# A change to a kernel

A Trainium2 kernel in raw Bass. Each change is traced through the code before it is run; then its result is given, and at the end why.

## The inputs

From the reference program:

~~~python
kernel_name = 'mk_audio_tower_d1_tok_audfeat1024_r4_4cb25a'
~~~

The reference program's inputs, by name, type and shape:

~~~text
x: float32 [32, 375, 256]
L0_tok_Wv: float32 [256, 256]
L0_tok_bv: float32 [256]
L0_tok_Wo: float32 [256, 256]
L0_tok_bo: float32 [256]
L0_tok_decay_w: float32 [32]
L0_attn_wq: float32 [256, 256]
L0_attn_bq: float32 [256]
L0_attn_wk: float32 [256, 256]
L0_attn_bk: float32 [256]
L0_attn_wv: float32 [256, 256]
L0_attn_bv: float32 [256]
L0_attn_wo: float32 [256, 256]
L0_attn_bo: float32 [256]
L0_ffn_router_w: float32 [256, 16]
L0_ffn_wg_r: float32 [16, 256, 64]
L0_ffn_wu_r: float32 [16, 256, 64]
L0_ffn_wd_r: float32 [16, 64, 256]
L0_ffn_wg_s: float32 [2, 256, 128]
L0_ffn_wu_s: float32 [2, 256, 128]
L0_ffn_wd_s: float32 [2, 128, 256]
~~~

## The kernel

This version passes the check below. Parts that the changes do not touch are left out, as marked.

~~~python
from contextlib import ExitStack
import concourse.bass as bass
from concourse import mybir
F32 = mybir.dt.float32
F32R = mybir.dt.float32r
BF16 = mybir.dt.bfloat16
I32 = mybir.dt.int32
U32 = mybir.dt.uint32
ALU = mybir.AluOpType
ACT = mybir.ActivationFunctionType
AX = mybir.AxisListType
P = 128
BANK = 512
EPS = 1e-5
MASKED = -3.0e38
# ... lines 16 to 19 left out
        self.S = self.S_in + 1
# ... lines 21 to 23 left out
        self.NT = -(-self.S // P)
        self.T = [min(P, self.S - P * t) for t in range(self.NT)]
# ... lines 26 to 36 left out
def wait_alone(eng, semaphore, value, passed):
    eng.wait_ge(semaphore, value)
    eng.sem_inc(passed, 1)
class SharedWeights:
# ... lines 41 to 49 left out
    def load(self, eng):
        for k in range(2):
            for dst, src in ((self.gate, self.wg_s), (self.up, self.wu_s)):
                eng.dma_start(dst[:, k, :, :], src.rearrange("n (k p) m -> k p n m", k=2)[k])\
# ... lines 54 to 56 left out
def attention_phase(nc, sem, sh, front, experts, h2_dram, x_sorted, y_sorted, pages_cleared,
                    x, tok_Wv, tok_bv, tok_Wo, tok_bo, decay_w, wq, bq, wk, bk, wv, bv, wo, bo):
    S, D, NT, T, B = sh.S, sh.D, sh.NT, sh.T, sh.B
    BAND = P + sh.TAPS
    GROUPS, UNITS = 4, 7
    CUT = [S - P * t for t in range(NT)]
# ... lines 63 to 67 left out
    with ExitStack() as ctx:
        def sb(name, shape, dt=F32):
            return ctx.enter_context(nc.sbuf_tensor(name, shape, dt))
        bank = [ctx.enter_context(nc.psum_tensor(f"bank{i}", [P, BANK], F32)) for i in range(8)]
        bank_max, bank_exp = bank[0:3], bank[3:5]
        bank_pv = bank[5]
        bank_dense = bank[6:8]
# ... lines 75 to 80 stand in the diff
        FILL = sh.PAGES * sh.PAGE * D // (B * P * 2)
        zeros = sb("zeros", [P, FILL])
        w_mix = [sb(f"w_mix_{s}", [P, 2, D], F32R) for s in ("hi", "lo")]
        w_q = [sb(f"w_q_{s}", [P, 2, D], F32R) for s in ("hi", "lo")]
        w_k = [sb(f"w_k_{s}", [P, 2, D], F32R) for s in ("hi", "lo")]
        w_v = [sb(f"w_v_{s}", [P, 2, D], F32R) for s in ("hi", "lo")]
# ... lines 87 to 90 left out
        bias_q = sb("bias_q", [P, 2])
        bias_k = sb("bias_k", [P, 2])
        x_in = [sb(f"x_in{p}", [P, NT, D]) for p in range(2)]
        q_flat, k_flat, mixed, *nT = front
# ... lines 95 to 105 left out
        k_rows = [sb(f"k_rows{p}", [P, 8, S], F32R) for p in range(2)]
# ... lines 107 to 111 left out
        attn_of = [sb(f"attn_of_{e}", [P, S]) for e in ("even", "odd")]
        sum_of = [sb(f"sum_of_{e}", [P, S]) for e in ("even", "odd")]
        attn_raw = sb("attn_raw", [P, S])
        sums_swapped = sb("sums_swapped", [P, S])
        sums = sb("sums", [P, S])
        recip = sb("recip", [P, S])
        attnT = [sb(f"attnT_{s}", [P, 2, S], F32R) for s in ("hi", "lo")]
        passed_dve, passed_pool, passed_sp = (sem(f"passed_{e}") for e in ("dve", "pool", "sp"))
# ... lines 120 to 131 left out
        rstd_done = sem("rstd_done")
        scaled_done = sem("row_scaled_done")
        shift_done = sem("row_shift_done")
        normed_done = sem("normed_done")
        resid_done = sem("resid_done")
# ... lines 137 to 142 stand in the diff
        exp_done = sem("exp_done")
        probs_masked = sem("probs_masked")
        pv_done = sem("pv_done")
        even_kept = sem("even_kept")
        odd_kept = sem("odd_kept")
# ... lines 148 to 172 left out
        one = resid[0][0:1, 2, 0:1]
# ... lines 174 to 178 left out
        with nc.Block() as block:
# ... lines 180 to 184 left out
            idents = sem("idents")
# ... lines 186 to 225 left out
            def _(eng):
# ... lines 227 to 231 left out
                eng.affine_select(out=ident[:, :], in_=ident[:, :], compare_op=ALU.not_equal, fill=1.0,
                                  base=0, pattern=[[-1, P]], channel_multiplier=1).then_inc(idents, 1)
                for c in range(2):
                    rows = slice(64 * c, 64 * c + 64)
                    eng.wait_ge(idents, 1 + 4 * c)
                    for h in range(2):
                        eng.affine_select(out=own_row[rows, h, :], in_=own_row[rows, h, :],
                                          compare_op=ALU.not_equal, fill=1.0, base=64 * h, pattern=[[-1, P]],
                                          channel_multiplier=1).then_inc(idents, 1)
# ... lines 241 to 246 stand in the diff
                eng.memset(moments[:, :, :], 1.0)
                eng.memset(neg_max[:, :, :, :], 0.0)
                for h in range(2):
                    eng.memset(max_parts[h][:, :, :].bitcast(F32), 0.0)
            @block.tensor
            def _(eng):
# ... lines 253 to 275 left out
            def _(eng):
# ... lines 277 to 301 left out
                for n, scale in (("wq", sh.HD ** -0.5), ("wk", 1.0)):
                    for e in range(2):
                        for h in range(2):
                            for k in range(2):
                                dst = perm[n][:, k, 128 * e + 64 * h:128 * e + 64 * h + 64]
                                src = raw[n][:, k, 128 * h:128 * h + 128].rearrange("p (j e f) -> p j e f", j=4, e=2)
                                eng.tensor_scalar(dst.rearrange("p (f j) -> p j f", j=4), src[:, :, e, :],
                                                  scale, None, ALU.mult)
                            dst = bias_perm[n][:, 128 * e + 64 * h:128 * e + 64 * h + 64]
                            src = bias_row[n][:, 128 * h:128 * h + 128].rearrange("p (j e f) -> p j e f", j=4, e=2)
# ... lines 312 to 327 left out
        class Step:
# ... lines 329 to 340 left out
            def names(b):
                mix, front, maxima, attend, finish = (0 <= b + d < B for d in (3, 2, 1, 0, -1))
# ... lines 343 to 345 left out
            def at(self, stage_shift, per, c):
                return (self.b + stage_shift) * per + c + self.i * (2 * per)
# ... lines 348 to 373 left out
        MAX_UNITS = [(0, (0, 1, 2, 3)), (1, (0, 1)), (1, (2, 3)), (2, (0,)), (2, (1,)), (2, (2,)), (2, (3,))]
        EXP_UNITS = [(2, (0, 1, 2, 3)), (1, (0, 1)), (1, (2, 3)), (0, (0,)), (0, (1,)), (0, (2,)), (0, (3,))]
# ... lines 376 to 378 left out
        def max_bank(n):
            return bank_max[1 if n == LAST_UNIT else n % 3]
        def units_since_same_bank(n):
            return {0: 4, 1: 2, 2: 4, LAST_UNIT: 2}.get(n, 3)
        with nc.Block() as block:
            @block.tensor
            def _(eng):
# ... lines 386 to 404 left out
                def conv(st, j):
                    if j == 0:
                        eng.wait_ge(x_loaded[(st.b + 1) % 2], st.turn(3, 32, 32))
                    ps = open_bank(st, f"conv{j}")
                    xs = x_in[(st.b + 1) % 2]
                    for t in range(NT):
                        n = min(BAND, S - t * P)
                        kk = sh.T_in[t]
                        last = eng.matmul(ps[:, t * P:t * P + n], xs[0:kk, t, j * P:(j + 1) * P],
                                          band[0:kk, 0:n], start=(t == 0), stop=(t == NT - 1),
                                          skip_group_check=True)
                    close(last)
# ... lines 417 to 428 left out
                def normed_T(st, j):
                    ps = open_bank(st, f"nT{j}")
                    if j == 0:
                        eng.wait_ge(normed_done, st.at(2, NT, NT))
                    for t in range(NT):
                        last = eng.transpose(ps[:, t * P:t * P + T[t]], normed[0:T[t], t, j * P:(j + 1) * P],
                                             ident[0:T[t], 0:T[t]])
                    close(last)
                def query_key(st, name, j, w):
                    ps = open_bank(st, f"{name}{j}")
                    if name == "q" and j == 0:
                        par, k = st.product("nT1")
                        eng.wait_ge(dense_read, k + 1)
                    src = nT[st.b % 2]
                    close(split_product(ps[:, 0:S], [([w[0][:, k, j * P:(j + 1) * P], w[1][:, k, j * P:(j + 1) * P]],
                                                      [src[0][:, k, :], src[1][:, k, :]]) for k in range(2)]))
                def values(st, n):
                    by_token(st, f"val{n}", [(0, 1), (2,)][n], nT[(st.b + 1) % 2], w_v)
# ... lines 447 to 450 left out
                def open_max(st, g, u):
                    n = g * UNITS + u
                    if u == 0 and g % 2 == 0:
                        eng.wait_ge(rows_loaded[(st.b + 1) % 2][g // 2], st.turn(1, 208, 208))
                    if not (st.b + 1 == 0 and isinstance(st.i, int) and n < 3):
                        eng.wait_ge(max_taken, st.at(1, GROUPS * UNITS, n + 1 - units_since_same_bank(n)))
                def scores_for_max(st, g, u, m):
                    ps = max_bank(g * UNITS + u)
                    t, heads = MAX_UNITS[u]
                    q, k = q_rows[(st.b + 1) % 2], k_rows[(st.b + 1) % 2]
# ... lines 461 to 467 stand in the diff
                def hide_later_keys(g, u):
                    ps = max_bank(g * UNITS + u)
                    t, heads = MAX_UNITS[u]
                    w, d, m = KEYS_OF[t], T[t], len(heads)
                    rows = slice(64 * (g % 2), 64 * (g % 2) + 64)
                    for h in (1, 0):
                        part, first = min(64, d - 64 * h), 64 * h
                        dst = ps[0:d, 0:m * w].rearrange("q (m w) -> q m w", w=w)[:, :, t * P + first:t * P + d]
                        group = slice(rows.start, rows.start + part)
                        eng.matmul(dst, own_row[group, h, 0:d], causal[group, h, 0:m, first:d],
                                   start=(h == 1), stop=False, skip_group_check=True)
                def open_exp(st, g, u):
                    n = g * UNITS + u
                    if u == 0 and g % 2 == 0:
                        eng.wait_ge(max_loaded[st.b % 2][g // 2], st.turn(0, 64, 64))
                    if not (st.b == 0 and isinstance(st.i, int) and n < 2):
                        eng.wait_ge(exp_done, st.at(0, GROUPS * UNITS, n - 1))
                def scores_for_exp(st, g, u, m):
                    ps = bank_exp[(g * UNITS + u) % 2]
                    t, heads = EXP_UNITS[u]
                    q, k = q_rows[st.b % 2], k_rows[st.b % 2]
                    w = CUT[t]
                    c, slot = 1 - g % 2, 4 * (g // 2) + heads[m]
                    last = eng.matmul(ps[0:T[t], m * w:(m + 1) * w],
                                      k[64 * c:64 * c + 64, slot, t * P:t * P + T[t]],
                                      q[64 * c:64 * c + 64, slot, t * P:S],
                                      start=(m == 0), stop=(m == len(heads) - 1), skip_group_check=True)
                    if m == len(heads) - 1:
                        last.then_inc(exp_scores, 1)
# ... lines 497 to 503 stand in the diff
                        if st.maxima and m < len(MAX_UNITS[u][1]):
                            scores_for_max(st, g, u, m)
                        if st.attend and m < len(EXP_UNITS[u][1]):
                            scores_for_exp(st, g, u, m)
                def products_with_values(st, g, shift, t):
# ... lines 509 to 516 left out
                    kk = T[t]
                    for j in range(4):
                        last = eng.matmul(bank_pv[32 * j:32 * j + 32, t * P:S],
# ... lines 520 to 525 left out
                def step(st):
                    for n in range(GROUPS * UNITS):
                        g, u = divmod(n, UNITS)
                        scores(st, g, u)
                        if n in (1, 2) and st.front:
                            hid_rows(st, n - 1)
                        if u == 4:
                            for t in range(NT):
                                if g == 0 and st.finish:
                                    products_with_values(st, 3, -1, t)
                                if g > 0 and st.attend:
                                    products_with_values(st, g - 1, 0, t)
                        if n == 7 and st.maxima:
                            values(st, 0)
# ... lines 540 to 554 stand in the diff
                        eng.wait_ge(w_o_split, 1)
                run_steps(eng, step)
            @block.scalar
            def _(eng):
                def take_hi(st, name, dst, rows=P, bias=None):
                    par, k = st.product(name)
                    eng.wait_ge(dense_done, k + 1)
                    src = bank_dense[par][0:rows, 0:S]
                    if bias is None:
                        ins = eng.activation(dst, src, ACT.Copy)
                    else:
                        ins = eng.activation(dst, src, ACT.Identity, bias=bias)
                    ins.then_inc(dense_hi, 1)
                def normalise(st):
                    eng.wait_ge(shift_done, st.at(2, 1, 1))
                    for t in range(NT):
                        eng.activation(normed[0:T[t], t, :], hid[st.b % 2][0:T[t], t, :], ACT.Identity,
                                       bias=shift_by[0:T[t], t:t + 1], scale=rstd[0:T[t], t:t + 1])\
                            .then_inc(normed_done, 1)
                def keep(st, g, shift):
                    half, e = g // 2, 1 - g % 2
                    if not (isinstance(st.i, int) and st.b + shift == 0 and half == 0):
                        eng.wait_ge(joined, st.at(shift, 2, half))
                    eng.wait_ge(pv_done, st.at(shift, GROUPS, g + 1))
                    eng.activation(sum_of[e][:, :], bank_pv[:, 0:S], ACT.Copy, scale=strip_half[:, 1 - e:2 - e])
                    eng.activation(attn_of[e][:, :], bank_pv[:, 0:S], ACT.Copy, scale=strip_half[:, e:e + 1])\
                        .then_inc(odd_kept if e else even_kept, 1)
                def exps(st, g, u):
                    n = g * UNITS + u
# ... lines 584 to 587 left out
                    eng.wait_ge(exp_scores, st.at(0, GROUPS * UNITS, n + 1))
                    t, heads = EXP_UNITS[u]
                    w = CUT[t]
                    first = heads[0]
                    eng.activation(probs[g % 2][0:T[t], first:first + len(heads), OFF[t]:OFF[t] + w],
                                   bank_exp[n % 2][0:T[t], 0:len(heads) * w].rearrange("k (m w) -> k m w", w=w),
                                   ACT.Exp).then_inc(exp_done, 1)
                def clear_pages(st, rows):
                    cleared = rows.rearrange("r d -> (r d)").rearrange("(b p a c) -> b p a c", b=B, p=P, a=2)
# ... lines 597 to 599 left out
                def first_key_rows(st, half):
                    if half == 0:
                        _, k = st.product("k1")
                        eng.wait_ge(dense_read, k + 1)
                        eng.wait_ge(rows_cleared, 2)
                    for c in range(2):
                        for n, part in enumerate((0, 1, 0)):
                            eng.dma_start(k_rows[0][ROWS[c] + 16 * n:ROWS[c] + 16 * n + 16, 4 * half:4 * half + 4, :]
                                          .bitcast(F32),
                                          k_flat[part][64 * half:64 * half + 64, c, :].bitcast(F32)
                                          ).then_inc(rows_loaded[0][half], 16)
                def step(st):
                    opens = isinstance(st.i, int) and st.b == -2
                    for n in range(GROUPS * UNITS):
                        g, u = divmod(n, UNITS)
                        if opens and n in (20, 27):
# ... lines 616 to 624 stand in the diff
                        if n == 7 and st.front:
# ... lines 626 to 633 stand in the diff
                                    eng.wait_ge(rows_loaded[(st.b + 1) % 2][h], st.turn(1, 208, 208))
# ... lines 635 to 653 stand in the diff
                    eng.wait_ge(dense_hi, st.hi_at + [m for m in HI if m in st.dense].index(name) + 1)
                    src = bank_dense[par][0:rows, 0:S]
                    if bias is None:
                        ins = eng.tensor_tensor(dst, src, hi.bitcast(F32), ALU.subtract)
                    else:
                        ins = eng.scalar_tensor_tensor(out=dst, in0=src, scalar=bias, in1=hi.bitcast(F32),
                                                       op0=ALU.add, op1=ALU.subtract)
# ... lines 661 to 680 stand in the diff
                    eng.wait_ge(max_lo, done)
                    eng.transpose(max_turned[half][:, :, :].rearrange("q t i -> q (t i)").bitcast(F32),
                                  max_parts[half][:, :, :].rearrange("q t i -> q (t i)").bitcast(F32)).then_inc(max_turns, 1)
                def hid_out(st, n):
                    par, k = st.product(f"hid{n}")
                    if n == 0 and not (isinstance(st.i, int) and st.b < 0):
                        eng.wait_ge(resid_done, st.at(0, NT, NT))
                    eng.wait_ge(dense_done, k + 1)
                    for m, t in enumerate([(0, 1), (2,)][n]):
                        last = eng.tensor_tensor(hid[st.b % 2][0:T[t], t, :], bank_dense[par][0:T[t], m * D:(m + 1) * D],
                                                 bias_mix[0:T[t], :], ALU.add)
                    last.then_inc(dense_read, 1)
                def norm_stats(st):
                    _, k = st.product("hid1")
                    eng.wait_ge(dense_read, k + 1)
                    for t in range(NT):
                        eng.bn_stats(stats[0:T[t], t, :], hid[st.b % 2][0:T[t], t, :]).then_inc(s_stats, 1)
                    for t in range(NT):
                        wait_alone(eng, s_stats, st.at(2, NT, t + 1), passed_dve)
                        eng.bn_aggr(moments[0:T[t], t, :], stats[0:T[t], t, :]).then_inc(moments_done, 1)
                def values(st, n):
                    par, k = st.product(f"val{n}")
                    if n == 0 and isinstance(st.i, int) and st.b == -1:
                        eng.wait_ge(val_cleared, 2)
                    eng.wait_ge(dense_done, k + 1)
                    for m, t in enumerate([(0, 1), (2,)][n]):
                        dst = val[(st.b + 1) % 2][0:T[t], t, :, :].rearrange("k a (q f) -> k a q f", q=4)[:, :, 0::3, :]
                        src = bank_dense[par][0:T[t], m * D:(m + 1) * D].rearrange("k (a e f) -> k a e f", e=2, f=16)
                        b = bias_v[0:T[t], :].rearrange("k (a e f) -> k a e f", e=2, f=16)
                        last = eng.tensor_tensor(dst, src, b, ALU.add)
                    last.then_inc(dense_read, 1)
                def out_sum(st, n):
# ... lines 713 to 718 left out
                    for m, t in enumerate([(0, 1), (2,)][n]):
                        last = eng.tensor_tensor(out_rows[(st.b - 1) % 2][0:T[t], t, :],
                                          bank_dense[par][0:T[t], m * D:(m + 1) * D],
                                          resid[(st.b - 1) % 2][0:T[t], t, :], ALU.add)
                    last.then_inc(dense_read, 1)
                def gather_sums(st, half, shift, piece):
                    if piece == 0:
                        wait_alone(eng, joined, st.at(shift, 2, half + 1), passed_dve)
                        eng.stream_shuffle(sums[:, :], sums_swapped[:, :], [(i + 16) % 32 for i in range(32)])\
                            .then_inc(sums_ready, 1)
                    else:
                        if piece == 1:
                            eng.wait_ge(sums_ready, st.at(shift, 2, half + 1))
                        cols = slice((piece - 1) * (S // 4), piece * (S // 4))
                        eng.reciprocal(recip[:, cols], sums[:, cols]).then_inc(recip_done, 1)
# ... lines 734 to 769 stand in the diff
                        if st.mix and n == 27:
# ... lines 771 to 776 stand in the diff
                    .then_inc(w_o_split, 1)
                hi_count = [0]
                FULL_HI = len(HI)
                def counted(st):
                    st.hi_at = hi_count[0] + st.i * (2 * FULL_HI)
# ... lines 782 to 785 left out
            def _(eng):
                def mask(st, g, t):
                    last_unit = (7, 3, 1)[t]
                    wait_alone(eng, exp_done, st.at(0, GROUPS * UNITS, g * UNITS + last_unit), passed_pool)
                    d = T[t]
                    blk = probs[g % 2][0:d, :, OFF[t]:OFF[t] + d]
                    eng.affine_select(out=blk, in_=blk, compare_op=ALU.is_ge, fill=0.0, base=0,
                                      pattern=[[0, 4], [1, d]], channel_multiplier=-1).then_inc(probs_masked, 1)
                def norm_scale(st):
                    wait_alone(eng, moments_done, st.at(2, NT, NT), passed_pool)
                    eng.tensor_scalar(var_eps[:, :], moments[:, :, 1], EPS, None, ALU.add).then_inc(var_done, 1)
# ... lines 797 to 804 left out
                def normalise(st, half, shift):
                    if shift == 0:
                        if st.finish:
# ... lines 808 to 819 left out
                def join(st, half, shift):
# ... lines 821 to 825 left out
                    eng.tensor_tensor(attn_raw[:, :], attn_of[0][:, :], attn_of[1][:, :], ALU.add)
                    eng.tensor_tensor(sums_swapped[:, :], sum_of[0][:, :], sum_of[1][:, :], ALU.add)\
                        .then_inc(joined, 1)
                def residual(st):
                    par = (st.b + 1) % 2
                    eng.wait_ge(dense_read, st.read_before("hid1"))
                    if st.finish:
                        _, k = st.product("out1")
                        eng.wait_ge(dense_read, k + 1)
                    for t in range(NT):
                        eng.tensor_tensor(resid[par][0:T[t], t, :], hid[par][0:T[t], t, :],
                                          bias_o[0:T[t], :], ALU.add).then_inc(resid_done, 1)
# ... lines 838 to 843 left out
                def step(st):
                    if st.front:
# ... lines 846 to 848 left out
                    for g in range(GROUPS):
                        if st.attend:
                            for t in reversed(range(NT)):
                                mask(st, g, t)
                        if g == 0 and st.finish:
                            join(st, 1, -1)
                        if g == 1 and st.finish:
# ... lines 856 to 862 stand in the diff
                run_steps(eng, step)
            @block.sync
            def _(eng):
                def load_x(st):
                    shift = 5
# ... lines 868 to 878 left out
                def rows(st, half, name):
                    par = st.b % 2
                    flat, dst, order = (q_flat, q_rows, (0, 0, 1)) if name == "q" else (k_flat, k_rows, (0, 1, 0))
# ... lines 882 to 886 left out
                    if st.attend and name == "q":
                        eng.wait_ge(exp_done, st.at(0, GROUPS * UNITS, 2 * UNITS * (half + 1)))
                    for c in range(2):
                        for n, part in enumerate(order):
                            eng.dma_start(dst[par][ROWS[c] + 16 * n:ROWS[c] + 16 * n + 16, 4 * half:4 * half + 4, 0:S]
# ... lines 892 to 914 left out
                def store(st):
# ... lines 916 to 922 left out
                    eng.dma_start(h2_dram[n, full:, :], out_rows[par][0:T[-1], NT - 1, :]).then_inc(stored[par], 16)
# ... lines 924 to 954 left out
    def at(self, shift, per=1, c=0):
        return (self.b + shift) * per + c + self.i * (self.unroll * per)
    def turn(self, shift, ring, per, c=0):
        return ((self.b + shift) // ring) * per + c + self.i * (self.unroll // ring * per)
def routing_phase(nc, sem, sh, experts, routed, base, h2_dram, x_sorted, route_dram, page_dram):
    D, E, NS = sh.D, sh.E, sh.NS
    TOKENS = sh.B * sh.S
    TILES = 4
    PAGE = sh.PAGE
    GROUPS = -(-TOKENS // (TILES * P))
    FULL = TOKENS // (TILES * P)
    REST = (TOKENS - FULL * TILES * P) // P
# ... lines 967 to 971 left out
    def group_rows(rows):
        whole = rows[0:FULL * TILES * P, :].rearrange("(g p t) f -> g p t f", p=P, t=TILES)
# ... lines 974 to 981 left out
    with ExitStack() as ctx:
        def sb(name, shape, dt=F32):
            return ctx.enter_context(nc.sbuf_tensor(name, shape, dt))
# ... lines 985 to 990 left out
        earlier = sb("earlier", [P, P], BF16)
# ... lines 992 to 997 left out
        nT = sb("r_normedT", [P, 2, TILES * P])
# ... lines 999 to 1042 left out
        passed_dve, passed_pool, passed_sp = (sem(f"r_passed_{e}") for e in ("dve", "pool", "sp"))
# ... lines 1044 to 1091 left out
        with nc.Block() as block:
            @block.tensor
            def _(eng):
# ... lines 1095 to 1097 left out
                def router(st):
                    src = nT
# ... lines 1100 to 1107 left out
                def split_product(out, w, c, st, shift):
                    n = tiles(st, shift) * P
                    rows = nT_of[(st.b + shift) % 2]
# ... lines 1111 to 1180 left out
            def _(eng):
                eng.wait_ge(experts.loaded, experts.LOADS)
                for parts, whole in ((w_gate, experts.gate), (w_up, experts.up)):
                    eng.activation(parts[0][:, :, :, :], whole[:, :, :, :], ACT.Copy).then_inc(w_hi, 1)
                def normalise(st):
# ... lines 1186 to 1189 left out
                    for t in range(tiles(st, 2)):
                        last = eng.activation(normed[(st.b + 2) % 4][:, t:t + 1, :], rows_of(st, 2, t, 1), ACT.Identity,
                                              bias=shift_by[par][:, t:t + 1], scale=rstd[par][:, t:t + 1])
# ... lines 1193 to 1199 left out
                def tanh_of(st, c):
# ... lines 1201 to 1204 left out
                    eng.activation(tanh[c][:, 0:n], bank_gate[c][:, 0:n], ACT.Tanh, scale=0.5).then_inc(tanh_done, 1)
                def keep_T(st, j):
# ... lines 1207 to 1209 left out
                    eng.activation(nT[:, j, 0:n], bank_T[j][:, 0:n], ACT.Copy).then_inc(nT_done, 1)
# ... lines 1211 to 1231 left out
            def _(eng):
# ... lines 1233 to 1243 left out
                def stats_of(st):
                    if not st.before(3, 1):
                        wait_alone(eng, moments_done, st.at(3), passed_dve)
# ... lines 1247 to 1250 left out
                def moments_of(st):
                    if not st.before(3, 1):
                        eng.wait_ge(shift_done, st.at(3))
                    wait_alone(eng, stats_done, st.at(3, 1, 1), passed_dve)
# ... lines 1255 to 1257 left out
                def gated_of(st, c):
                    n = tiles(st, 0) * P
                    eng.wait_ge(tanh_done, st.at(0, 2, c + 1))
                    eng.scalar_tensor_tensor(out=gated[c][:, 0:n], in0=tanh[c][:, 0:n], scalar=1.0,
                                             in1=bank_gate[c][:, 0:n], op0=ALU.add, op1=ALU.mult).then_inc(gated_done, 1)
# ... lines 1263 to 1270 left out
                def result(st, half):
# ... lines 1272 to 1275 left out
                    rows = rows_of(st, -1, 2 * half, 2).rearrange("p t d -> p (t d)")
# ... lines 1277 to 1279 left out
                def top_values(st):
                    wait_alone(eng, logits_kept, st.at(1, 1, 1), passed_dve)
# ... lines 1282 to 1284 left out
                def top_experts(st):
                    wait_alone(eng, top_step, st.at(1, TOP, 1), passed_dve)
# ... lines 1287 to 1319 left out
                def take_ranks(st):
# ... lines 1321 to 1324 left out
                    eng.tensor_tensor(beyond[:, :], ps_total, spare[:, :], ALU.add).then_inc(state_step, 1)
# ... lines 1326 to 1330 left out
                def count_pages(st, more):
                    state_ready(st, 1 + more)
                    eng.scalar_tensor_tensor(out=new_pages[:, :], in0=beyond[:, :], scalar=float(more * PAGE),
                                             in1=(grows if more == 1 else new_pages)[:, :],
                                             op0=ALU.is_gt, op1=ALU.add).then_inc(state_step, 1)
                def give_pages(st):
                    state_ready(st, 5)
                    eng.tensor_tensor_scan(given[st.b % 2][:, :], ones[:, :], new_pages[:, :],
                                           given[(st.b + 1) % 2][:, E - 1:E], ALU.mult, ALU.add).then_inc(state_step, 1)
                def pass_pages(st, n):
                    state_ready(st, 6)
                    eng.scalar_tensor_tensor(out=passed[:, n, :], in0=given[st.b % 2][:, :], scalar=page_no[:, n:n + 1],
                                             in1=passed[:, n, :], op0=ALU.is_le, op1=ALU.add).then_inc(state_step, 1)
# ... lines 1344 to 1346 left out
                def move_start(st):
                    state_ready(st, 9)
                    eng.scalar_tensor_tensor(out=moved[:, :], in0=new_pages[:, :], scalar=float(-PAGE),
                                             in1=moved_end[:, :], op0=ALU.mult, op1=ALU.add).then_inc(state_step, 1)
                def new_spare(st):
                    eng.wait_ge(slot_step, st.at(0, SLOT, 1))
                    eng.scalar_tensor_tensor(out=spare[:, :], in0=new_pages[:, :], scalar=float(-PAGE),
                                             in1=beyond[:, :], op0=ALU.mult, op1=ALU.add).then_inc(state_step, 1)
                def end_step(st):
                    eng.tensor_tensor(step_end[:, :], grows[:, :], moved_end[:, :], ALU.mult).then_inc(state_step, 1)
                def new_end(st):
                    state_ready(st, 12)
                    eng.wait_ge(slot_step, st.at(0, SLOT, 3))
                    eng.tensor_tensor(page_end[:, :], page_end[:, :], step_end[:, :], ALU.add).then_inc(state_step, 1)
                def beyond_last(st):
# ... lines 1362 to 1364 left out
                    eng.scalar_tensor_tensor(out=over[:, 0:n, :], in0=place[:, 0:n, :], scalar=0.0,
                                             in1=over_tokens(moved, n), op0=ALU.is_ge, op1=ALU.mult).then_inc(slot_step, 1)
# ... lines 1367 to 1382 left out
                def slot_sums(st):
                    n = tiles(st, 0)
                    wait_alone(eng, slot_step, st.at(0, SLOT, 5), passed_dve)
                    eng.tensor_reduce(slot_f[:, 0:n, :], slot_parts[:, 0:n, :, :], AX.X, ALU.add).then_inc(slot_step, 1)
# ... lines 1387 to 1393 left out
                def sum_all(st):
                    n = tiles(st, 0)
                    wait_alone(eng, exps_done, st.at(0, 1, 1), passed_dve)
                    eng.tensor_reduce(all_sum[:, 0:n], exps[st.b % 2][:, 0:n, 0:E], AX.X, ALU.add).then_inc(weight_step, 1)
# ... lines 1398 to 1401 left out
                def divisor(st):
                    n = tiles(st, 0)
                    eng.wait_ge(weight_step, st.at(0, WEIGHT, 2))
                    eng.scalar_tensor_tensor(out=denominator[:, 0:n], in0=all_sum[:, 0:n], scalar=1e-9,
                                             in1=top_sum[:, 0:n], op0=ALU.mult, op1=ALU.add).then_inc(weight_step, 1)
# ... lines 1407 to 1484 left out
                wait_alone(eng, state_step, STATE * GROUPS, passed_dve)
                eng.tensor_reduce(pages_f[:, :], passed[:, :, :], AX.X, ALU.add).then_inc(page_step, 1)
# ... lines 1487 to 1491 left out
            def _(eng):
# ... lines 1493 to 1504 left out
                eng.affine_select(out=ident[:, :], in_=ident[:, :], compare_op=ALU.not_equal, fill=1.0,
                                  base=0, pattern=[[-1, P]], channel_multiplier=1)
                eng.affine_select(out=earlier[:, :], in_=earlier[:, :], compare_op=ALU.is_gt, fill=0.0,
                                  base=0, pattern=[[1, P]], channel_multiplier=-1)
# ... lines 1509 to 1512 left out
                def norm_scale(st):
# ... lines 1514 to 1517 left out
                    eng.tensor_scalar(var_eps[:, 0:n], moments[:, 0:n, 1], EPS, None, ALU.add).then_inc(var_done, 1)
# ... lines 1519 to 1542 left out
            def _(eng):
# ... lines 1544 to 1569 left out
                for p in range(4):
                    whole, left = (GROUPS // 4, 0) if p < 3 else (GROUPS // 4 - 1, 32 * REST)
                    eng.wait_ge(scattered[p], 32 * TILES * whole + left)
# ... lines 1573 to 1593 left out
def pages_phase(nc, sem, sh, routed, base, x_sorted, y_sorted, route_dram, page_dram, out_rows):
    D, E, MR = sh.D, sh.E, sh.MR
    FOURS = sh.PAGES // 4
    BATCHES = sh.B * sh.S // (2 * P)
# ... lines 1598 to 1600 left out
    RING = 4
# ... lines 1602 to 1608 left out
    def batch_rows(rows):
        whole = rows[0:(BATCHES - 1) * 2 * P, :].rearrange("(g p h t) f -> g h p (t f)", p=P, h=2, t=2)
# ... lines 1611 to 1618 left out
    with ExitStack() as ctx:
        def sb(name, shape, dt=F32):
            return ctx.enter_context(nc.sbuf_tensor(name, shape, dt))
# ... lines 1622 to 1663 left out
        with nc.Block() as block:
            @block.tensor
            def _(eng):
# ... lines 1667 to 1674 left out
                def transposes(st):
                    rows = x_rows[(st.b + 2) % RING]
# ... lines 1677 to 1731 left out
            def _(eng):
# ... lines 1733 to 1737 left out
                def tanh_of(st):
# ... lines 1739 to 1743 left out
                    eng.activation(tanh[:, :, :], gate, ACT.Tanh, scale=0.5).then_inc(tanh_done, 1)
# ... lines 1745 to 1770 left out
            def _(eng):
                def gated_of(st):
# ... lines 1773 to 1777 left out
                    eng.scalar_tensor_tensor(out=gated[:, :, :], in0=tanh[:, :, :], scalar=1.0, in1=gate,
                                             op0=ALU.add, op1=ALU.mult).then_inc(gated_done, 1)
# ... lines 1780 to 1821 left out
            def _(eng):
                eng.memset(ident[:, :], 0.0).then_inc(p_zeroed, 1)
                eng.wait_ge(p_zeroed, 1)
                eng.affine_select(out=ident[:, :], in_=ident[:, :], compare_op=ALU.not_equal, fill=1.0,
                                  base=0, pattern=[[-1, P]], channel_multiplier=1).then_inc(p_consts, 1)
# ... lines 1827 to 1886 left out
def audio_tower(nc, x, tok_Wv, tok_bv, tok_Wo, tok_bo, decay_w, wq, bq, wk, bk, wv, bv, wo, bo,
# ... lines 1888 to 1897 left out
    with ExitStack() as ctx:
        def sem(name):
            return ctx.enter_context(nc.semaphore(name))
        def sb(name, shape, dt=F32):
            return ctx.enter_context(nc.sbuf_tensor(name, shape, dt))
        pages_cleared = sem("pages_cleared")
        experts = SharedWeights(sh, sb, sem, router_w, wg_s, wu_s, wd_s)
        with ExitStack() as first_use:
            front = [[first_use.enter_context(nc.sbuf_tensor(f"{name}_{part}", [P, 2, sh.S], F32R))
                      for part in ("hi", "lo")] for name in ("q_flat", "k_flat", "mixed", "normedT0", "normedT1")]
            attention_phase(nc, sem, sh, front, experts, h2_dram, x_sorted, y_sorted, pages_cleared,
                            x, tok_Wv, tok_bv, tok_Wo, tok_bo, decay_w, wq, bq, wk, bk, wv, bv, wo, bo)
        routed = RoutedWeights(sh, sb, sem, wg_r, wu_r, wd_r)
        base = sb("base", [P, sh.ROW_TILES, sh.D])
        routing_phase(nc, sem, sh, experts, routed, base, h2_dram.rearrange("b s d -> (b s) d"), x_sorted,
                      route_dram, page_dram)
        pages_phase(nc, sem, sh, routed, base, x_sorted, y_sorted, route_dram, page_dram,
# ... lines 1915 to 1934 left out
~~~

## The check

Each version is built for the chip and then run in the instruction-level simulator with its race detector on. The run must end, and the outputs must be finite and agree with the reference within bounds. A version can fail by a data race, a semaphore race, a deadlock, NaN or inf, wrong values, a read of memory that it has not written, or a refusal by the build. The simulator fills memory that was never written with NaN and refuses most reads of bytes that still belong to an earlier tile. The race detector takes semaphore waits and drains, with what follows from them, as order. Queue order serves between TensorE's matmuls and transposes, except in the row-tile case below; on another engine it does not order a compute instruction's write after an earlier compute instruction's read, whatever the distance. It also counts as data races, when nothing orders them, two engines on one PSUM bank and 32-partition quadrant, reads included; two matmuls from different row tiles of one tiling mode into one bank and quadrant; and two Pool instructions in which different Q7 cores both read or both write the same 16 partitions, the cores being counted from each operand's start partition. A wait on an engine's compute instruction covers its earlier compute instructions. Most reads of SBUF or PSUM bytes last written under another tensor's name are refused, padding included.

## Change 1, to the kernel above

~~~diff
--- before.py
+++ after.py
@@ -75,6 +75,8 @@
         ident = sb("ident", [P, P])
         own_row = sb("own_row", [P, 2, P], BF16)
         causal = sb("causal", [P, 2, 4, P], BF16)
+        late_keys = sb("late_keys", [P, S])
+        masked = sb("masked", [P, S])
         band = sb("band", [P, BAND])
         strip_half = sb("strip_half", [P, 2])
         minus_half = sb("minus_half", [P, NT])
@@ -137,6 +139,7 @@
         max_scores = sem("max_scores")
         max_taken = sem("max_taken")
         max_hi = sem("max_hi")
+        late_set = sem("late_set")
         max_lo = sem("max_lo")
         max_turns = sem("max_turns")
         exp_scores = sem("exp_scores")
@@ -241,6 +244,10 @@
                         eng.affine_select(out=causal[rows, h, :, :], in_=causal[rows, h, :, :],
                                           compare_op=ALU.is_ge, fill=MASKED, base=64 * h,
                                           pattern=[[0, 4], [-1, P]], channel_multiplier=1).then_inc(idents, 1)
+                eng.memset(late_keys[:, :], 0.0).then_inc(late_set, 1)
+                eng.wait_ge(late_set, 1)
+                eng.affine_select(out=late_keys[:, :], in_=late_keys[:, :], compare_op=ALU.is_ge, fill=MASKED,
+                                  base=2 * P, pattern=[[-1, S]], channel_multiplier=1).then_inc(late_set, 1)
                 eng.wait_ge(idents, 9)
                 eng.memset(minus_half[:, :], -0.5)
                 eng.memset(zeros[:, :], 0.0)
@@ -461,7 +468,7 @@
                     w = KEYS_OF[t]
                     rows, slot = slice(64 * (g % 2), 64 * (g % 2) + 64), 4 * (g // 2) + heads[m]
                     last = eng.matmul(ps[0:T[t], m * w:(m + 1) * w], q[rows, slot, t * P:t * P + T[t]],
-                                      k[rows, slot, 0:w], start=False, stop=(m == len(heads) - 1),
+                                      k[rows, slot, 0:w], start=(t == NT - 1), stop=(m == len(heads) - 1),
                                       skip_group_check=True)
                     if m == len(heads) - 1:
                         last.then_inc(max_scores, 1)
@@ -497,7 +504,8 @@
                 def scores(st, g, u):
                     if st.maxima:
                         open_max(st, g, u)
-                        hide_later_keys(g, u)
+                        if MAX_UNITS[u][0] < NT - 1:
+                            hide_later_keys(g, u)
                     if st.attend:
                         open_exp(st, g, u)
                     for m in range(4):
@@ -540,15 +548,15 @@
                         if n == 9 and st.front:
                             normed_T(st, 0)
                             normed_T(st, 1)
-                        if n in (13, 15) and st.front:
-                            query_key(st, "q", (13, 15).index(n), w_q)
+                        if n in (12, 15) and st.front:
+                            query_key(st, "q", (12, 15).index(n), w_q)
                         if n == 17 and st.front:
                             query_key(st, "k", 0, w_k)
                             query_key(st, "k", 1, w_k)
                         if n in (20, 22) and st.finish:
                             out_rows_(st, (20, 22).index(n))
-                        if n in (24, 27) and st.mix:
-                            conv(st, (24, 27).index(n))
+                        if n in (23, 27) and st.mix:
+                            conv(st, (23, 27).index(n))
                         if n == 27 and st.maxima:
                             values(st, 1)
                     if isinstance(st.i, int) and st.b == 0:
@@ -616,9 +624,9 @@
                             first_key_rows(st, (20, 27).index(n))
                         if st.attend:
                             exps(st, g, u)
-                        if n == 14 and st.attend:
+                        if n == 12 and st.attend:
                             clear_pages(st, x_sorted)
-                        if n == 16 and st.attend:
+                        if n == 25 and st.attend:
                             clear_pages(st, y_sorted)
                         if n == 5 and st.finish:
                             keep(st, 3, -1)
@@ -626,8 +634,8 @@
                             normalise(st)
                         if st.front and n in (9, 10):
                             take_hi(st, f"nT{n - 9}", nT[st.b % 2][0][:, n - 9, :])
-                        if n in (11, 18) and st.attend:
-                            keep(st, (11, 18).index(n), 0)
+                        if n == 18 and st.attend:
+                            keep(st, 1, 0)
                         if st.front and n == 13:
                             if not (isinstance(st.i, int) and st.b == -2):
                                 for h in range(2):
@@ -635,19 +643,21 @@
                         if st.front and n in (13, 15):
                             j = (13, 15).index(n)
                             take_hi(st, f"q{j}", q_flat[0][:, j, :], bias=bias_q[:, j:j + 1])
+                        if n == 16 and st.attend:
+                            keep(st, 0, 0)
                         if st.front and n == 17:
                             for j in range(2):
                                 take_hi(st, f"k{j}", k_flat[0][:, j, :], bias=bias_k[:, j:j + 1])
-                        if st.mix and n in (25, 27):
-                            j = (25, 27).index(n)
+                        if n == 26 and st.attend:
+                            keep(st, 2, 0)
+                        if st.mix and n in (23, 27):
+                            j = (23, 27).index(n)
                             take_hi(st, f"conv{j}", mixed[0][:, j, :])
-                        if n == 25 and st.attend:
-                            keep(st, 2, 0)
                 run_steps(eng, step)
             @block.vector
             def _(eng):
-                HALF_1_AT = {10: (0, 1), 12: (2,), 14: (3,), 16: (4,)}
-                HALF_0_AT = {21: (0,), 23: (1, 2), 25: (3,), 26: (4,)}
+                HALF_1_AT = {10: (0,), 11: (1,), 12: (2,), 14: (3,)}
+                HALF_0_AT = {21: (0,), 22: (1,), 25: (2,), 26: (3,)}
                 HI = ["nT0", "nT1", "q0", "q1", "k0", "k1", "conv0", "conv1"]
                 def take_lo(st, name, dst, hi, rows=P, bias=None):
                     par, k = st.product(name)
@@ -661,20 +671,26 @@
                     ins.then_inc(dense_read, 1)
                 def maxima(st, g, u):
                     n = g * UNITS + u
-                    eng.wait_ge(max_scores, st.at(1, GROUPS * UNITS, n + 1))
                     t, heads = MAX_UNITS[u]
                     hf, e = g // 2, g % 2
                     w = KEYS_OF[t]
-                    src = max_bank(n)[0:T[t], 0:len(heads) * w].rearrange("q (m w) -> q m w", w=w)
                     first = 4 * e + heads[0]
                     dst = neg_max[0:T[t], t, hf, first:first + len(heads)]
-                    eng.tensor_reduce(dst, src, AX.X, ALU.max, negate=True).then_inc(max_taken, 1)
+                    if t < NT - 1:
+                        eng.wait_ge(max_scores, st.at(1, GROUPS * UNITS, n + 1))
+                        src = max_bank(n)[0:T[t], 0:len(heads) * w].rearrange("q (m w) -> q m w", w=w)
+                        eng.tensor_reduce(dst, src, AX.X, ALU.max, negate=True).then_inc(max_taken, 1)
+                    else:
+                        wait_alone(eng, max_scores, st.at(1, GROUPS * UNITS, n + 1), passed_dve)
+                        eng.tensor_tensor_reduce(out=masked[0:T[t], :], in0=max_bank(n)[0:T[t], 0:w],
+                                                 in1=late_keys[0:T[t], :], scale=-1.0, scalar=-MASKED,
+                                                 op0=ALU.add, op1=ALU.min, accum_out=dst).then_inc(max_taken, 1)
                 def turn_maxima(st, half, shift):
                     parts = max_parts[half][:, :, 0:16].rearrange("q t (c s m) -> q t c s m", c=2, s=2)
                     whole = neg_max[:, :, half, :].rearrange("q t (c m) -> q t c m", c=2)
                     done = st.at(shift, 2, half + 1)
                     eng.wait_ge(max_taken, st.at(shift, GROUPS * UNITS, 2 * UNITS * (half + 1)))
-                    eng.tensor_copy(parts[:, :, :, 0, :], whole).then_inc(max_hi, 1)
+                    eng.tensor_tensor(parts[:, :, :, 0, :], whole, whole, ALU.max).then_inc(max_hi, 1)
                     eng.wait_ge(max_hi, done)
                     eng.tensor_tensor(parts[:, :, :, 1, :], whole, parts[:, :, :, 0, :].bitcast(F32), ALU.subtract)\
                         .then_inc(max_lo, 1)
@@ -734,36 +750,41 @@
                 def step(st):
                     for n in range(GROUPS * UNITS):
                         g, u = divmod(n, UNITS)
-                        if st.finish and n == 25:
+                        if st.finish and n == 24:
                             out_sum(st, 1)
                         if st.mix and n == 26:
                             take_lo(st, "conv0", mixed[1][:, 0, :], mixed[0][:, 0, :])
-                        if n == 19 and st.maxima:
+                        if st.maxima and n == 8:
+                            values(st, 0)
+                        if st.front and n == 18:
+                            take_lo(st, "k1", k_flat[1][:, 1, :], k_flat[0][:, 1, :], bias=bias_k[:, 1:2])
+                        if n == 18 and st.maxima:
                             turn_maxima(st, 0, 1)
                         if st.finish and n == 21:
                             out_sum(st, 0)
                         if st.maxima:
                             maxima(st, g, u)
+                        if st.front and n == 1:
+                            hid_out(st, 0)
                         if st.front and n == 2:
-                            hid_out(st, 0)
                             hid_out(st, 1)
                             norm_stats(st)
                         if n == 4 and st.attend:
                             turn_maxima(st, 1, 0)
-                        if st.maxima and n == 7:
-                            values(st, 0)
-                        if st.front and n in (9, 10):
-                            j = n - 9
-                            take_lo(st, f"nT{j}", nT[st.b % 2][1][:, j, :], nT[st.b % 2][0][:, j, :])
+                        if st.front and n == 10:
+                            for j in range(2):
+                                take_lo(st, f"nT{j}", nT[st.b % 2][1][:, j, :], nT[st.b % 2][0][:, j, :])
+                        if st.front and n == 13:
+                            take_lo(st, "q0", q_flat[1][:, 0, :], q_flat[0][:, 0, :], bias=bias_q[:, 0:1])
                         if st.finish and n in HALF_1_AT:
                             for piece in HALF_1_AT[n]:
                                 gather_sums(st, 1, -1, piece)
-                        if st.front and n in (13, 15):
-                            j = (13, 15).index(n)
-                            take_lo(st, f"q{j}", q_flat[1][:, j, :], q_flat[0][:, j, :], bias=bias_q[:, j:j + 1])
-                        if st.front and n == 17:
-                            for j in range(2):
-                                take_lo(st, f"k{j}", k_flat[1][:, j, :], k_flat[0][:, j, :], bias=bias_k[:, j:j + 1])
+                        if st.front and n == 14:
+                            take_lo(st, "q1", q_flat[1][:, 1, :], q_flat[0][:, 1, :], bias=bias_q[:, 1:2])
+                        if st.finish and n == 14:
+                            gather_sums(st, 1, -1, 4)
+                        if st.front and n == 16:
+                            take_lo(st, "k0", k_flat[1][:, 0, :], k_flat[0][:, 0, :], bias=bias_k[:, 0:1])
                         if st.attend and n in HALF_0_AT:
                             for piece in HALF_0_AT[n]:
                                 gather_sums(st, 0, 0, piece)
@@ -771,6 +792,8 @@
                             take_lo(st, "conv1", mixed[1][:, 1, :], mixed[0][:, 1, :])
                         if st.maxima and n == 27:
                             values(st, 1)
+                        if st.attend and n == 27:
+                            gather_sums(st, 0, 0, 4)
                 eng.tensor_copy(w_o[0][:, :, :], raw["wo"]).then_inc(w_o_hi, 1)
                 eng.wait_ge(w_o_hi, 1)
                 eng.tensor_tensor(w_o[1][:, :, :], raw["wo"], w_o[0][:, :, :].bitcast(F32), ALU.subtract)\
@@ -856,7 +879,7 @@
                             normalise(st, 1, -1)
                         if g == 1 and st.attend:
                             join(st, 0, 0)
-                        if g == 3 and st.maxima:
+                        if g == 2 and st.maxima:
                             residual(st)
                     if st.attend:
                         normalise(st, 0, 0)
~~~

### Trace

1. Hunks in order.
- SBUF: new fp32 tiles `late_keys` and `masked`, `[P, S]`.
- New semaphore `late_set`.
- Pool set-up: memset and `affine_select` of `late_keys`, each incrementing `late_set`.
- `scores_for_max`: `start=(t == NT - 1)`.
- `scores`: `hide_later_keys` skipped for t = NT-1.
- PE step: q0 moves from n=13 to 12, conv0 from 24 to 23.
- ACT step: `clear_pages` to 12 and 25; `keep(st, 0, 0)` from 11 to 16; `keep(st, 2, 0)` from 25 to 26; `take_hi` conv0 from 25 to 23.
- DVE: new `HALF_1_AT` and `HALF_0_AT`; `maxima` for t=2 becomes `tensor_tensor_reduce` over `max_bank`, `late_keys`, `masked`; `turn_maxima` copy becomes a max of `whole` with itself.
- DVE step: `out_sum`, `values`, `take_lo`, `hid_out`, `turn_maxima` and `gather_sums` piece 4 move.
- Pool step: `residual` moves from g=3 to g=2.

2. Who orders the write of `late_keys` before DVE reads it? The select raises `late_set` to 2, and no printed line waits for 2. `eng.wait_ge(idents, 9)` covers only the earlier selects. The writer sits in the first `nc.Block()` and the reader in the second. The block end's ordering is not printed. `moments` and `neg_max`, memset at the end of the same Pool body, also carry no increment. This stays open as a possible race.

3. Mask values and `start`. `base=2 * P`, `pattern=[[-1, S]]`, `channel_multiplier=1` keeps an element where 256 + p - col >= 0, so keys up to the query's own index are 0 and later keys are `MASKED`. With `scale=-1.0` and `ALU.min` the accumulator holds min(-(s + mask)) = -max; masked entries become about +3e38, finite in fp32 and equal to the seed `-MASKED`. Units with t=2 have one head, so m=0 only and `dst` is `[T[2], 1]`. The single matmul with `start=True` clears the bank's written bits and overwrites, as the Trainium skill's page "PSUM — Partial Sum Buffer" states for a first matmul. One input is in PSUM and one in SBUF, which is allowed. `KEYS_OF` is left out, so w = S for t=2 is not confirmed. The arithmetic holds.

4. Writes to `masked` on one engine. Units 3, 4, 5, 6 write `masked[0:T[2], :]` in turn. Before unit n, DVE waits `max_scores >= n+1`; PE waited `max_taken >= n+1-3` before those scores, which covers unit n-3 only. These waits leave unit n-1's write to queue order alone. The check excludes a write after an earlier read from queue order; this is a write after a write, so it is only a possible report. DVE first executes it in the first step with `st.maxima`.

5. `keep(st, 0, 0)` at ACT n=16: can ACT reach it? PE at n=11 (g=1, u=4) issues `products_with_values(st, 0, 0, t)`, giving `pv_done` 1. PE at n=18 issues group 1 into the same `bank_pv`; its waits are in lines left out, and `keep` at 16 precedes that point. `keep` waits `joined >= st.at(0, 2, 0)`, given by Pool's `join(st, 1, -1)` at g=0, which follows `keep(st, 3, -1)` at n=5. On Pool, `join(st, 0, 0)` at g=1 needs both keeps (16 and 18), as it needed 18 before. No cycle among these lines.

6. Dense products in PE order: hid0 (n=1), hid1 (2), val0 (7), nT0, nT1 (9), q0 (12), q1 (15), k0, k1 (17), out0 (20), out1 (22), conv0 (23), conv1, val1 (27). DVE `dense_read` order after the change: hid0 (1), hid1 (2), val0 (8), nT0, nT1 (10), q0 (13), q1 (14), k0 (16), k1 (18), out0 (21), out1 (24), conv0 (26), conv1, val1 (27). The sequence matches, so the counts keep their meaning. Whether each read can be reached is a separate question.

7. DVE `take_lo(st, "q1", ...)` at n=14, placed after `maxima` of unit 14. It waits `dense_hi` for q1, which ACT gives at n=15 after `dense_done` of q1. PE issues q1 at n=15 after `scores(st, 2, 1)`. `open_max` for n=15 waits `max_taken >= 15 + 1 - units_since_same_bank(15)` = 13 in the step, that is units 0 to 12. DVE has issued 15 by then. ACT at n=15 runs `exps` of unit 15, needing PE's scores at 15, then `take_hi` q1. `open_bank` for q1 is left out; with two dense banks the previous user of q1's bank is nT1, read at n=10. Closed: DVE only stalls.

8. DVE `take_lo(st, "k0", ...)` at n=16, after `maxima` 16. PE issues k0 at n=17 after `scores` 17, which needs `max_taken >= 15`; DVE has 17. k0's bank last held q0, read at 13. PE then opens k1, whose bank held q1, read at 14. ACT reaches n=17 through `keep(st, 0, 0)`, traced in step 5. k1 is taken at n=18 before `maxima` 18, with 18 units counted, and PE needs nothing further for it. No cycle.

9. `turn_maxima(st, 0, 1)` at 18 waits `max_taken >= 14`, met since unit 13. `out_sum(st, 1)` at the head of n=24 needs out1 at PE n=22, needing `max_taken >= 20`; DVE has 24. conv0 at PE n=23 takes out0's bank, read at DVE n=21. ACT takes conv0 at 23. `values(st, 0)` at the head of n=8: PE's val0 at n=7 needs `max_taken >= 5`. All met.

10. `gather_sums` against Pool. Half 0 piece 0 at n=21 waits `joined` from `join(st, 0, 0)`, which needs `keep` at 18 and PE's products at 18, needing `mask(st, 1, t)` earlier on Pool. Pool's `normalise(st, 1, -1)` at g=1 follows `mask(st, 1, 0)`, which needs `exp_done >= 14`, and piece 4 at DVE n=14 now sits behind `take_lo` q1 of step 7. That needs PE and ACT at 15 only, neither of which needs that `normalise` by a printed line. Half 0 piece 4 at the end of n=27 still gives four `recip_done` increments per half. `recip` is rewritten at n=22 after `sums_ready`, which follows `joined`, itself after Pool's `normalise`.

11. `residual` at g=2 follows `mask(st, 2, 0)` (`exp_done >= 21`) and waits `dense_read` of out1, given at DVE n=24. Pool's g=3 masks come later and serve the next step's products at n=4. DVE up to 24 needs `joined` from g=1, earlier on Pool. `hid_out(st, 0)` at n=1 waits `resid_done` of an earlier step. Closed. `keep(st, 2, 0)` at 26 needs PE's products at 25 and `joined >= st.at(0, 2, 1)`, given at g=1.

12. ACT reading a dense bank while DVE reads it: `take_lo` waits `dense_hi` first. `clear_pages` moves only the issue point.

13. The max of `whole` with itself has both inputs at partition 0, and writes the same destination as the copy did. Whether the builder accepts `tensor_tensor_reduce` with these operands, the Trainium skill does not say. Space grows by 2·S·4 bytes per partition, about 3 KiB at most for NT=3; the total cannot be formed.

14. Weighing. Every moved wait traced in steps 5 to 11 is satisfiable, and the product order is kept. No fault is certain. The riskiest new accesses are the back-to-back writes of `masked` and the read of `late_keys`, ordered on the writer's side by `eng.wait_ge(late_set, 1)` and on the reader's by the block boundary; `wait_alone(eng, max_scores, ...)` orders the PSUM read. A race report there is the likeliest failure, a build refusal next. The version is expected to pass.

Verdict before the run: it passes the check (chance of passing: 62 in 100).

### Result

The version failed with a data race.

~~~text
RaceCondition: Serialization hazard (Pool instruction with Q7 core 0 writing SBUF partitions 64-79 then Pool instruction with Q7 core 4 writing SBUF partitions 64-79): the earlier instruction is Pool instruction #18 and engine Pool is only synchronized with Pool instructions through #14 when the current instruction issues; two Q7 cores both reading, or both writing, the same 16 SBUF partitions at the same time can corrupt data and hang the Pool engine (seen on trn2 hardware). Make the Pool engine wait for the earlier instruction's completion before it issues the current one.
Earlier instruction:
I-109 :  PL TensorScalarAffineSelect out=[dt.bfloat16@causal_set+66048:[[1024, 64], [1, 512]]] in=[R[Pool_val_-10374682_110], dt.bfloat16@causal_set+66048:[[1024, 64], [1, 512]]] base=64 pattern=[[0, 4], [-1, 128]] channel_multiplier=1 compare_op=AluOpType.is_ge fill_value=nan  update:S[idents]++1
Current instruction:
I-112 :  PL Memset out=[dt.float32@late_keys_set:[[376, 128], [1, 376]]] mode=Const constant=0  update:S[late_set]++1
~~~

## Trying a fix

The message pairs Pool instruction #18 (I-109), the last `causal` select, with I-112, the memset of `late_keys`. In the `c` loop's second pass `rows` is 64 to 127, so with cores counted from the start partition core 0 writes 64-79; the memset starts at partition 0, so core 4 does. The last wait before it, `eng.wait_ge(idents, 1 + 4 * c)`, asks for 5 and reaches #14; the second pass's four selects, #15 to #18, raise `idents` to 9. `eng.wait_ge(idents, 9)` guarded the former next memset, but the change put the `late_keys` lines ahead of it. A repair can make Pool wait for 9 before that memset. Moving this wait up also covers the later memsets; the added select and the printed memsets after it all start at partition 0.

~~~diff
--- before.py
+++ after.py
@@ -245,9 +245,9 @@
                                           compare_op=ALU.is_ge, fill=MASKED, base=64 * h,
                                           pattern=[[0, 4], [-1, P]], channel_multiplier=1).then_inc(idents, 1)
+                eng.wait_ge(idents, 9)
                 eng.memset(late_keys[:, :], 0.0).then_inc(late_set, 1)
                 eng.wait_ge(late_set, 1)
                 eng.affine_select(out=late_keys[:, :], in_=late_keys[:, :], compare_op=ALU.is_ge, fill=MASKED,
                                   base=2 * P, pattern=[[-1, S]], channel_multiplier=1).then_inc(late_set, 1)
-                eng.wait_ge(idents, 9)
                 eng.memset(minus_half[:, :], -0.5)
                 eng.memset(zeros[:, :], 0.0)
~~~

The count 9 is reached by one identity select and eight loop selects, all issued earlier on Pool, so the wait ends and covers #18. Every later printed set-up write starts at partition 0 and keeps one core per 16 partitions. No count or space total changes. The stop came during set-up, so it may have hidden a fault in the second block: successive writes of `masked`, the left-out `KEYS_OF`, or a moved wait. The traced waits close, which makes a pass more likely than not. Chance of passing: 74 in 100.

The patched version failed with a data race.

~~~text
RaceCondition: Single-core race (core 0)
WRITE(masked) without proper synchronization with prior op WRITE(masked) which is DVE instruction #80, but this WRITE is only synchronized with DVE instructions through #76.
Prior Instruction I-4369 : DVE TENSOR_TENSOR_REDUCE_ADD_MIN out=[dt.float32@masked_set:[[376, 120], [1, 376]], dt.float32@neg_max_set+32:[[48, 120], [1, 1]]] in=[dt.float32@bank0_set:[[512, 120], [1, 376]], dt.float32@late_keys_set:[[376, 120], [1, 376]], 300000000000000000000000000000000000000, -1] isa_opcode=174 verify=True op_name=TENSOR_TENSOR_REDUCE_ADD_MIN rd1_en=True subdim=0 shape=CustomDveShape.TTSS imm2=0.0 row=1 perf_max=0 stateful=False 
[cut]
~~~

### A second try, on top of the first

The Pool fault is gone; it had hidden a data race between writes of `masked`, the possible report step 4 named. Earlier DVE instruction #80, I-4369, writes `masked` and a `neg_max` column from `bank0`; the later write is synchronized only through #76. The rest is cut. `masked` is one buffer for units 3 to 6. Before unit n, DVE waits only for `max_scores` n + 1. PE issued those scores after `max_taken` reached n - 1 or n - 2, for a bank distance of 2 or 3, so that wait never covers unit n - 1. The `tensor_tensor_reduce` line set it off. A repair can have DVE wait for its own previous completion: `max_taken` at n in this step. That also covers the last write of the previous group or step; alternating buffers would leave some distances uncovered.

~~~diff
--- before.py
+++ after.py
@@ -682,4 +682,5 @@
                         eng.tensor_reduce(dst, src, AX.X, ALU.max, negate=True).then_inc(max_taken, 1)
                     else:
+                        eng.wait_ge(max_taken, st.at(1, GROUPS * UNITS, n))
                         wait_alone(eng, max_scores, st.at(1, GROUPS * UNITS, n + 1), passed_dve)
                         eng.tensor_tensor_reduce(out=masked[0:T[t], :], in0=max_bank(n)[0:T[t], 0:w],
~~~

Every unit raises `max_taken` once on DVE, so n is reached by work already issued and cannot deadlock; the unit's own increment comes after the wait and cannot spoil it. The wait covers all earlier writes of `masked`. A plain wait before `wait_alone` already stands in `norm_stats`. What remains is a race or wrong value later in the second block, such as a moved `take_lo`, `gather_sums` or `residual`; steps 5 to 11 found those closed. Chance of passing: 77 in 100.

The patched version passed the check.

The passing run confirms both waits together against this check; neither patch ran on a chip. The new wait orders each write of `masked` after the one before it. No printed line reads `masked`, so no printed value depends on which of two writes came last; the run shows that the wait meets the check, not that a chip needed it. At u=3 it orders more than `masked` needs; a slice of `masked` per u would be another place. "already stands in `norm_stats`" is loose: `bn_stats` stands between; `moments_of` prints the two waits together. "found those closed" holds for reachability, not for races or values.

## Why change 1 failed

Two rules decide. Pool's Q7 cores are counted from each operand's start partition, and two cores may not write the same 16 partitions unordered, whatever tensor they write; the check and the message say so. Before the change, the wait for 9 stood between the half-height selects and the next full-height memset. The Trainium skill's "GPSIMD Engine Reference" agrees that consecutive Pool instructions are no barrier between cores, and the message reports corruption and hangs on trn2.

The second comes from the second run: the check did not let DVE's queue order stand for the order of two successive units' writes of the same bytes; a semaphore wait that covers the earlier one, or an explicit drain between them, must. Before the change, each unit wrote only its own `neg_max` columns, and no scratch tile was shared.

The trace in hindsight. Step 2 quoted the deciding wait and dismissed it: "`eng.wait_ge(idents, 9)` covers only the earlier selects." It asked only who reads `late_keys`. No step compared the start partitions of Pool instructions, though `rows = slice(64 * c, 64 * c + 64)` stands just above a memset on `[:, :]`, and the check states the rule on Q7 cores.

Step 4 had the second fault: it saw that unit n-1's write of `masked` was left to queue order, but called it "only a possible report", because the check's sentence on queue order names a write after a read. The second run settled it. Its `n+1-3` does not hold for the last unit, likely 27 of the 28 units of a step: `units_since_same_bank` gives 2 there, so the wait covers unit n-2; unit n-1 is still uncovered.

Step 14 named the writes of `masked` as the likeliest failure, yet expected a pass. Its other suspect, the read of `late_keys`, was not reported: the patched version still prints no DVE wait on `late_set` and passes. The moved waits of steps 5 to 11 also stand in it unchanged.

To carry over. When a Pool instruction is inserted, compare its start partition with those of the earlier Pool instructions that no completion wait or drain covers; overlapping partitions that both read or both write under different starts need a wait or an explicit drain between them even for different tensors. Check whether the insertion landed above a wait that separated such a pair. Under this check, a scratch output that nobody reads can still race with itself: between two close writes of it on DVE, look for a wait that covers the earlier one, directly or through another engine.
